# A change to a kernel

A Trainium2 kernel in raw Bass. Each change is traced through the code before it is run; then its result is given, and at the end why.

## The inputs

From the reference program:

~~~python
kernel_name = 'mk_adaln_ffn_d1_seqx_r4_4272a4'
~~~

The reference program's inputs, by name, type and shape:

~~~text
x: float32 [128, 64, 1024]
cond_128: float32 [128, 128]
L0_cond_W0: float32 [128, 128]
L0_cond_b0: float32 [128]
L0_cond_W1: float32 [128, 128]
L0_cond_b1: float32 [128]
L0_cond_W2: float32 [128, 8]
L0_cond_b2: float32 [8]
L0_cond_weight: float32 [8, 64, 64, 1]
L0_cond_bias_k: float32 [8, 64]
L0_ffn_router_weight: float32 [64, 1024]
L0_ffn_router_bias: float32 [64]
L0_ffn_expert_bias: float32 [64, 1024]
~~~

## The kernel

This version passes the check below. Parts that the changes do not touch are left out, as marked.

~~~python
import concourse.bass as bass
from concourse import mybir
from contextlib import ExitStack
FP32 = mybir.dt.float32
ALU = mybir.AluOpType
ACT = mybir.ActivationFunctionType
AX = mybir.AxisListType
P = 128
Q = 32
NQ = P // Q
B, C, H = 128, 64, 1024
K = 8
NE = 64
TOP = 8
D = 128
PAIR = P // C
NJ = B // PAIR
OT = 4
GT = 8
NG = NJ // GT
# ... lines 21 to 26 stand in the diff
GS = C // (OS * NQ)
SLOTS = 26
EARLY = NJ // 2
HG = GT // 2
UNITS = [(0, HG), (HG, HG)] + [(GT * g, GT) for g in range(1, NG)]
# ... lines 32 to 37 stand in the diff
    w_koi = weight.rearrange("k o i u -> k o (i u)")
    ctx = ExitStack()
    with ctx:
        def sb(name, shape):
            return ctx.enter_context(nc.sbuf_tensor(name, shape, FP32))
        def banks(name, n=1):
            return ctx.enter_context(nc.psum_tensor(name, [P, n * BANK], FP32))
        def sem(name):
            return ctx.enter_context(nc.semaphore(name))
        x_sb = sb("x_sb", [P, SLOTS, H])
        xT_sb = sb("xT_sb", [P, 2, HB // 2, GT, Q])
        out_sb = sb("out_sb", [P, OT, H])
        experts_sb = sb("experts_sb", [P, H])
        zp_sb = sb("zp_sb", [P, GT, P])
        z_halves = sb("z_halves", [P, GT, 2, NE])
        z_sb = z_halves[:, :, 0, :]
# ... lines 54 to 59 left out
        inv_sums = sb("inv_sums", [P, 2, GT])
        w_inv = sb("w_inv", [P, GT])
        w_sum = sb("w_sum", [P, KEEP])
        out_bias = sb("out_bias", [P, KEEP])
        sT_sb = sb("sT_sb", [P, GT, P])
        aT_own = sb("aT_own", [P, OWN, C])
# ... lines 66 to 75 stand in the diff
        w2_sb = sb("w2_sb", [D, K])
        att_shifted, att_exp = sb("att_shifted", [B, K]), sb("att_exp", [B, K])
# ... lines 78 to 90 stand in the diff
        sT_closing = xT_sb[:, 0].rearrange("p c t r -> p (c t r)")[:, 0:2 * GT * P].rearrange("p (w t n) -> p w t n", w=2, t=GT)
        p_ps = banks("p_ps", NQ)
        out_ps = [banks("out_ps0", HH), banks("out_ps1", HH)]
# ... lines 94 to 104 stand in the diff
        mats_loaded = sem("mats_loaded")
        router_loaded, rb_loaded = sem("router_loaded"), sem("rb_loaded")
        experts_loaded = sem("experts_loaded")
        x_loaded = [sem(f"x_loaded{s}") for s in range(SLOTS)]
        stored = [sem(f"stored{k}") for k in range(OT)]
# ... lines 110 to 120 stand in the diff
        late_done, late_kept = sem("late_done"), sem("late_kept")
        xT_ready = [sem("xT_low_ready"), sem("xT_high_ready")]
        half_done, zp_done, zp_kept = sem("half_done"), sem("zp_done"), sem("zp_kept")
        z_done, z_halves_kept, z_kept = sem("z_done"), sem("z_halves_kept"), sem("z_kept")
        logits_done, logits_kept = sem("logits_done"), sem("logits_kept")
        logit_bias_ready, logit_bias_scaled = sem("logit_bias_ready"), sem("logit_bias_scaled")
        shifted_ready, exp_ready = sem("shifted_ready"), sem("exp_ready")
        shares_ready = sem("shares_ready")
        sT_done, sT_kept = sem("sT_done"), sem("sT_kept")
        head, chain = sem("head"), sem("chain")
        out_bias_ready, aT_own_ready = sem("out_bias_ready"), sem("aT_own_ready")
        out_begun, out_done, out_kept = sem("out_begun"), sem("out_done"), sem("out_kept")
        def ring_parts(start, n, size):
            at = start % size
            cut = min(n, size - at)
            return [(at, 0, cut)] + ([(0, cut, n)] if cut < n else [])
        TAIL = FIRST[NG - 2]
# ... lines 138 to 145 stand in the diff
            return out_ps[1][:] if g == 1 else p_high if g == NG - 1 else sT_ps
        def scores_of(u):
            return scores[:, HG:GT] if u == 1 else scores[:, 0:UNITS[u][1]]
        def unit_of(j):
            return j // HG if j < GT else j // GT + 1
        def first_bank(j, half):
            at = BANK * ((2 * j + half + 1) % 3)
# ... lines 153 to 167 stand in the diff
                sp.dma_start(w_rows[Q * q:Q * q + Q].rearrange("p f i -> p (f i)"),
                             w_koi.rearrange("k (s q f) i -> q (k s) (f i)", s=OS, q=NQ)[q]).then_inc(mats_loaded, 16)
            sp.dma_start(bias_rows, bias_k.unsqueeze(1).to_broadcast([K, OS, C])).then_inc(mats_loaded, 16)
            for j in range(PAIR, GT + HG):
                load_x(j)
            for p in range(PAIR):
# ... lines 174 to 184 stand in the diff
                sp.wait_ge(zp_done, b + 1)
                for j in range(SLOTS - GT + HG * b, SLOTS - GT + HG * (b + 1)):
                    load_x(j)
            for j in range(NJ):
                sp.wait_ge(out_kept, j + 1)
                if j < NJ - PAIR:
                    sp.dma_start(out_tiles[j], out_sb[:, j % OT, :]).then_inc(stored[j % OT], 16)
                else:
                    sp.dma_start(out_tiles[j][:, 0:BANK], out_sb[:, j % OT, 0:BANK]).then_inc(stored[j % OT], 16)
                    sp.wait_ge(last_kept, j - NJ + PAIR + 1)
                    sp.dma_start(out_tiles[j][:, BANK:H], out_sb[:, j % OT, BANK:H]).then_inc(stored[j % OT], 16)
                if j % PAIR == PAIR - 1:
                    for k in range(j - PAIR + 1, j + 1):
                        if k + SLOTS < NJ:
                            sp.wait_ge(out_done, k + 1)
                            load_x(k + SLOTS)
            for k in range(OT):
                sp.wait_ge(stored[k], 16 * (NJ // OT) + (16 if k >= OT - PAIR else 0))
        @block.gpsimd
        def _(pool):
            pool.memset(ident[:], 0.0).then_inc(consts_set, 1)
            pool.wait_ge(consts_set, 1)
# ... lines 207 to 212 stand in the diff
                    pool.wait_ge(logits_kept, u)
                pool.tensor_tensor(logit_bias[:, 0:n], ab_all[:, start:start + n].unsqueeze(2).to_broadcast([P, n, NE]),
                                   r_sum.unsqueeze(1).to_broadcast([P, n, NE]), ALU.mult).then_inc(logit_bias_scaled, 1)
# ... lines 216 to 239 stand in the diff
            def keep_zp(g):
                act.wait_ge(zp_done, g + 2)
                act.wait_ge(z_done, g + 1)
                nc.scalar.activation(zp_sb[:].rearrange("p t (q r) -> p q t r", q=NQ),
                                     p_ps[:].rearrange("p (q n) -> p q n", q=NQ)[:, :, 0:Q * GT].rearrange("p q (t r) -> p q t r", t=GT),
                                     ACT.Copy).then_inc(zp_kept, 1)
            def keep_z(g):
                act.wait_ge(z_done, g + 2)
                act.wait_ge(logits_done, g + 1)
                nc.scalar.activation(z_halves[:], z_ps.rearrange("p (t s e) -> p t s e", t=GT, s=2), ACT.Copy).then_inc(z_halves_kept, 1)
            def keep_sT(g, part):
                act.wait_ge(sT_done, 2 * g + part + 1)
                if 1 <= g < NG - 2:
                    act.wait_ge(out_done, FIRST[g])
                tiles = slice(GT // 2 * part, GT // 2 * (part + 1))
                nc.scalar.activation(sT_of(g)[:, tiles], sT_bank(g).rearrange("p (t n) -> p t n", t=GT)[:, tiles], ACT.Copy).then_inc(sT_kept, 1)
            def exponentials(u):
                act.wait_ge(shifted_ready, u + 1)
                nc.scalar.activation(scores_of(u), scores_of(u), ACT.Exp).then_inc(exp_ready, 1)
            def keep_out(j):
                cols = slice(0, BANK if j >= NJ - PAIR else H)
# ... lines 261 to 268 stand in the diff
            def keep_pair(g, pair):
                keep_out(FIRST[g] + 2 * pair)
                keep_out(FIRST[g] + 2 * pair + 1)
            def keep_mats(tiles, first, h, done, kept):
                act.wait_ge(done, 1)
# ... lines 274 to 323 stand in the diff
            keep_sT(1, 0)
            keep_sT(1, 1)
            keep_z(2)
            keep_pair(1, 0)
# ... lines 328 to 356 left out
        def _(dve):
            def turn_pair(g, half, pair):
                j, t = FIRST[g] + 2 * pair, 2 * pair
                if pair == 0 and g >= 2:
                    dve.wait_ge((half_done, zp_done)[half], g - 1 + 2 * half)
                if half == 0:
                    for k in (j, j + 1):
                        dve.wait_ge(x_loaded[k % SLOTS], 16 * (k // SLOTS + 1))
                last = nc.vector.transpose(xT_sb[:, half, :, t:t + 2, :].rearrange("p c t r -> p t c r"),
                                           x_sb[:, j % SLOTS:j % SLOTS + 2, H // 2 * half:H // 2 * (half + 1)].rearrange("p t (c r) -> p t c r", r=Q))
                if pair == GT // 2 - 1:
                    last.then_inc(xT_ready[half], 1)
            def turn(g, half):
                for pair in range(GT // 2):
                    turn_pair(g, half, pair)
            def keep_first(j):
# ... lines 373 to 385 stand in the diff
            nc.vector.tensor_scalar(att_shifted[:], att_ps, att_max[:, 0:1], None, ALU.subtract).then_inc(net_dve, 1)
            dve.wait_ge(net_act, 3)
            nc.vector.tensor_reduce(att_total[:], att_exp[:], AX.X, ALU.add).then_inc(net_dve, 1)
            dve.wait_ge(net_dve, 4)
            nc.vector.reciprocal(att_inv[:], att_total[:]).then_inc(net_dve, 1)
            dve.wait_ge(net_dve, 5)
# ... lines 392 to 408 stand in the diff
                n = UNITS[u][1]
                logits = first_logit_ps[u] if u < 2 else logit_ps
                dve.wait_ge(logit_bias_ready, u + 1)
                dve.wait_ge(logits_done, u + 1)
                nc.vector.tensor_tensor(scores_of(u), logits[:, 0:NE * n].rearrange("p (t e) -> p t e", t=n), logit_bias[:, 0:n],
                                        ALU.add).then_inc(logits_kept, 1)
            def softmax(u):
                start, n = UNITS[u]
                now, kept = scores_of(u), shares[:, 1:n + 1]
                def step(m):
                    dve.wait_ge(chain, STEPS * u + m)
                dve.wait_ge(logits_kept, u + 1)
                nc.vector.tensor_reduce(row_max[:, 0:n], now, AX.X, ALU.max).then_inc(head, 1)
# ... lines 422 to 429 stand in the diff
                    last = nc.vector.max(top8[:, k, :], now[:, k, :])
                last.then_inc(chain, 1)
                step(2)
                nc.vector.tensor_reduce(sums[:, 1, 0:n], top8[:, 0:n], AX.X, ALU.add).then_inc(chain, 1)
                if u >= 1:
                    dve.wait_ge(sT_done, max(1, 2 * u - 2))
                for k in range(n):
                    last = nc.vector.match_replace(shares[:, k + 1, :], top8[:, k, :], now[:, k, :], 0.0)
                last.then_inc(chain, 1)
# ... lines 439 to 443 left out
                if start + n > KEEP:
                    dve.wait_ge(out_kept, start + n - KEEP)
                nc.vector.tensor_tensor(w_inv[:, 0:n], sums[:, 0, 0:n], inv_sums[:, 1, 0:n], ALU.mult)
                for at, a, b in ring_parts(start, n, KEEP):
                    last = nc.vector.tensor_tensor(w_sum[:, at:at + b - a], sums[:, 1, a:b], inv_sums[:, 0, a:b], ALU.mult)
                last.then_inc(chain, 1)
# ... lines 450 to 453 left out
                for at, a, b in ring_parts(start, n, KEEP):
                    last = nc.vector.tensor_tensor(out_bias[:, at:at + b - a], w_sum[:, at:at + b - a], ab_all[:, start + a:start + b], ALU.mult)
                last.then_inc(out_bias_ready, 1)
# ... lines 457 to 459 left out
                    dve.wait_ge(out_done, start + n - OWN)
                for k in range(n):
                    last = nc.vector.scalar_tensor_tensor(aT_own[:, (start + k) % OWN, :], ident_pair[:], w_inv[:, k:k + 1],
                                                          aT_all[:, start + k, :], ALU.mult, ALU.add)
# ... lines 464 to 479 stand in the diff
                    turn(g + 2, 0)
                    turn(g + 2, 1)
            for j in range(NJ - PAIR, NJ):
                dve.wait_ge(stored[j % OT], 16 * (j // OT))
                dve.wait_ge(out_done, j + 1)
                nc.vector.tensor_scalar(out_sb[:, j % OT, BANK:H], out_bank(j)[:, BANK:H], w_sum[:, j % KEEP:j % KEEP + 1],
                                        out_bias[:, j % KEEP:j % KEEP + 1], ALU.mult, ALU.add).then_inc(last_kept, 1)
        @block.tensor
        def _(pe):
            def make_half(g, half, part=slice(0, HB // 4)):
# ... lines 490 to 500 stand in the diff
                    for q in range(NQ):
# ... lines 502 to 508 stand in the diff
                if part.stop == HB // 4:
                    last.then_inc((half_done, zp_done)[half], 1)
            def make_z(g):
                pe.wait_ge(zp_kept, g + 2)
                for t in range(GT):
                    last = nc.tensor.transpose(z_ps[:, P * t:P * t + P], zp_sb[:, t, :], ident[:])
                last.then_inc(z_done, 1)
            def make_sT(g):
                pe.wait_ge(shares_ready, g + 2)
                for t in range(GT):
                    last = nc.tensor.transpose(sT_bank(g)[:, P * t:P * t + P], shares[:, t:t + 2, :].rearrange("p t e -> p (t e)"), ident[:])
                    if (t + 1) % (GT // 2) == 0:
                        last.then_inc(sT_done, 1)
            def make_logits(u):
                start, n = UNITS[u]
                into = first_logit_ps[u] if u < 2 else logit_ps
                pe.wait_ge(z_kept, u + 1)
                for t in range(n):
                    for b in range(PAIR):
                        rows = slice(C * b, C * b + C)
                        last = nc.tensor.matmul(into[rows, NE * t:NE * t + NE], aT_all[rows, start + t, :],
                                                z_sb[rows, (start + t) % GT, :], start=True, stop=True)
# ... lines 531 to 538 stand in the diff
                    for c in range(HC // 2):
# ... lines 540 to 558 stand in the diff
                for t in range(HG):
                    last = nc.tensor.transpose(first_sT_ps[:, P * t:P * t + P], shares[:, t:t + 2, :].rearrange("p t e -> p (t e)"), ident[:])
                last.then_inc(sT_done, 1)
            def make_mats(tiles, done):
                for f in range(GS):
                    for q in range(NQ):
                        for p in range(PAIR):
                            at = BANK * (q % 2) + P * f
                            last = nc.tensor.matmul(out_ps[q // 2][C * p:C * p + C, at:at + P],
                                                    w_rows[Q * q:Q * q + Q, f, :], att_diag[Q * q:Q * q + Q, p, :, tiles],
                                                    start=True, stop=True, tile_position=(Q * q, C * p))
                last.then_inc(done, 1)
            def out_turn(g, k, turn):
                j = FIRST[g] + k
                s, into, sT = j % SLOTS, out_bank(j), sT_of(g)
                own, own_low, own_high = j % OWN, (k + 1) % GT if g >= 1 else k - k % HG + (k + 1) % HG, k
                if turn == 0:
# ... lines 576 to 582 stand in the diff
                        pe.wait_ge(logits_kept, NG + 1)
                        pe.wait_ge(sT_kept, 2 * (NG - 1))
                    elif j in (TAIL + 7, TAIL + 8):
# ... lines 586 to 592 stand in the diff
                first, last = turn == 0, turn == 1
                low, high = slice(0, C), slice(C, P)
                to_a, to_b = slice(BANK * turn, BANK * turn + BANK), slice(BANK - BANK * turn, 2 * BANK - BANK * turn)
                nc.tensor.matmul(into[low, to_a], aT_own[low, own, :], x_sb[low, s, to_a],
                                 start=first, stop=last)
                nc.tensor.matmul(into[low, to_b], sT[high, own_high, low], experts_sb[high, to_b],
                                 start=first, stop=last)
                nc.tensor.matmul(into[high, to_a], sT[low, own_low, high], experts_sb[low, to_a],
                                 start=first, stop=last)
                done = nc.tensor.matmul(into[high, to_b], aT_own[high, own, :], x_sb[high, s, to_b],
                                        start=first, stop=last)
                done.then_inc(out_done if last else out_begun, 1)
            def out_pair(g, pair):
                for turn in range(2):
                    for k in (2 * pair, 2 * pair + 1):
                        out_turn(g, k, turn)
            pe.wait_ge(consts_set, 3)
            pe.wait_ge(cond_loaded, 16)
            nc.tensor.transpose(condT_ps, cond_sb, ident[:]).then_inc(net_pe, 1)
            pe.wait_ge(net_loaded[0], 32)
            nc.tensor.matmul(h1_ps, b0_row, ones[0:1, 0:B], start=True, stop=False)
            pe.wait_ge(net_dve, 1)
            nc.tensor.matmul(h1_ps, w0_sb, condT_sb, start=False, stop=True).then_inc(net_pe, 1)
            pe.wait_ge(net_loaded[1], 32)
# ... lines 617 to 626 stand in the diff
            nc.tensor.matmul(att_ps, h2T_sb, w2_sb[:], start=False, stop=True).then_inc(net_pe, 1)
            turn_first(0)
            pe.wait_ge(net_dve, 6)
# ... lines 630 to 663 stand in the diff
            pe.wait_ge(out_kept, 3)
            make_first_sT(1)
            make_half(1, 1, slice(HB // 8, HB // 4))
            out_turn(0, 4, 0)
            out_turn(0, 5, 0)
            make_z(1)
# ... lines 670 to 682 stand in the diff
            make_logits(3)
            out_pair(1, 1)
            for g in range(3, NG - 1):
                make_half(g, 0)
                out_pair(g - 2, 2)
                make_half(g, 1)
                out_pair(g - 2, 3)
                pe.wait_ge(zp_kept, g + 2)
# ... lines 691 to 698 left out
            pe.wait_ge(zp_kept, NG + 1)
# ... lines 700 to 706 left out
            pe.wait_ge(out_kept, TAIL + 4)
# ... lines 708 to 732 left out
~~~

## The check

Each version is built for the chip and then run in the instruction-level simulator with its race detector on. The run must end, and the outputs must be finite and agree with the reference within bounds. A version can fail by a data race, a semaphore race, a deadlock, NaN or inf, wrong values, a read of memory that it has not written, or a refusal by the build. The simulator fills memory that was never written with NaN and refuses most reads of bytes that still belong to an earlier tile.

## Change 1, to the kernel above

~~~diff
--- before.py
+++ after.py
@@ -21,6 +21,7 @@
 FIRST = [GT * g for g in range(NG)]
 HB = H // Q
 HC = H // P
+RB = HB + NQ - 1
 BANK = 512
 HH = H // BANK
 OS = 4
@@ -32,6 +33,7 @@
 OWN = 12
 KEEP = 16
 STEPS = 8
+R_STEPS = 5
 def adaln_ffn_kernel(nc, x, cond, w0, b0, w1, b1, w2, b2, weight, bias_k, router, router_bias, expert_bias, out):
     x_tiles = x.rearrange("b c h -> (b c) h").rearrange("(j p) h -> j p h", p=P)
     out_tiles = out.rearrange("b c h -> (b c) h").rearrange("(j p) h -> j p h", p=P)
@@ -66,10 +68,9 @@
         aT_all = sb("aT_all", [P, NJ, C])
         row_terms = sb("row_terms", [P, 2 * NE + NJ])
         r_sum, rb_all, ab_all = row_terms[:, 0:NE], row_terms[:, NE:2 * NE], row_terms[:, 2 * NE:]
-        rT4 = sb("rT4", [P, NQ, HC, NE])
+        rT4 = sb("rT4", [P, RB, NE])
         ident = sb("ident", [P, P])
         ident_pair = sb("ident_pair", [P, C])
-        r_total = sb("r_total", [NE, 1])
         ones = sb("ones", [P, P])
         act_warm = sb("act_warm", [P, 1])
         own_slice = sb("own_slice", [P, OS])
@@ -78,13 +79,13 @@
         att_max, att_total, att_inv = sb("att_max", [B, 1]), sb("att_total", [B, 1]), sb("att_inv", [B, 1])
         cond_sb, condT_sb, w0_sb, w1_sb, h1T_sb, h2T_sb, wide = [out_sb[:, 0, P * n:P * n + P] for n in range(7)]
         att_wide = wide.rearrange("b (q k s) -> b q k s", q=NQ, k=K)
-        router_sb = out_sb[0:NE, 1, :]
-        rT_sb = out_sb[:, 2, 0:HC * NE].rearrange("p (c e) -> p c e", c=HC)
+        router4 = xT_sb[:, 1].rearrange("p c t r -> p (c t r)")[:, 0:NE // Q * RB * Q].rearrange("p (s h) -> p s h", s=NE // Q)
+        r_parts = sT_sb[0:Q].rearrange("p t n -> p (t n)")[:, 0:HB // 2 * NE].rearrange("p (b e) -> p b e", e=NE)
         att_diag = out_sb[:, 2, HC * NE:].rearrange("p (a s j) -> p a s j", a=PAIR, s=OS)
         w_rows = out_sb[:, 3, 0:GS * C].rearrange("p (f i) -> p f i", f=GS)
         bias_rows = out_sb[0:Q, 3, GS * C:GS * C + C]
-        first_xT = [x_sb[:, SLOTS - GT + HG * b:SLOTS - GT + HG * (b + 1), :].rearrange("p t h -> p (t h)")
-                    .rearrange("p (c t n) -> p c t n", c=HC, t=HG) for b in range(2)]
+        first_xT = x_sb[:, SLOTS - GT:SLOTS - HG, :].rearrange("p t h -> p (t h)").rearrange("p (c t n) -> p c t n", c=HC, t=HG)
+        next_xT = x_sb[:, SLOTS - HG:SLOTS, :].rearrange("p t h -> p (t h)").rearrange("p (b t r) -> p b t r", b=HB, t=HG)
         rows_free = scores[0:1].rearrange("p t e -> p (t e)")
         b0_row, b1_row, b2_row, rb_row = (rows_free[:, 0:D], rows_free[:, D:2 * D], rows_free[:, 2 * D:2 * D + K],
                                           rows_free[:, 3 * D:3 * D + NE])
@@ -94,11 +95,11 @@
         z_ps, logit_ps, sT_ps = p_ps[:, 0:2 * BANK], p_ps[:, BANK:2 * BANK], p_ps[:, 2 * BANK:4 * BANK]
         condT_ps, h1_ps = out_ps[0][:, 0:B], out_ps[0][:, BANK:BANK + B]
         h2_ps, att_ps = out_ps[1][:, 0:B], out_ps[1][:, BANK:BANK + K]
-        attT_ps, rT_ps = out_ps[0][:, 0:B], p_ps[:, 0:BANK]
-        terms_ps = p_ps[:, 3 * BANK + P * PAIR:3 * BANK + P * PAIR + 3 * NE].rearrange("p (f e) -> p f e", f=3)
-        first_zp_ps = [p_ps[:, 3 * BANK + P * PAIR * b:3 * BANK + P * PAIR * (b + 1)] for b in range(2)]
-        first_z_ps = [out_ps[1][:, P * PAIR * b:P * PAIR * (b + 1)] for b in range(2)]
-        first_logit_ps = [out_ps[1][:, BANK + NE * HG * b:BANK + NE * HG * (b + 1)] for b in range(2)]
+        attT_ps = out_ps[0][:, 0:B]
+        terms_ps = p_ps[:, 0:3 * NE].rearrange("p (f e) -> p f e", f=3)
+        first_zp_ps = p_ps[:, 3 * BANK:3 * BANK + P * PAIR]
+        first_z_ps, next_z_ps = out_ps[1][:, 0:P * PAIR], out_ps[1][:, 0:P * HG]
+        first_logit_ps = [out_ps[1][:, BANK:BANK + NE * HG], p_ps[:, 0:NE * HG]]
         first_sT_ps = out_ps[0][:, 0:P * HG]
         cond_loaded = sem("cond_loaded")
         net_loaded = [sem(f"net_loaded{layer}") for layer in range(3)]
@@ -110,11 +111,12 @@
         consts_set = sem("consts_set")
         net_pe, net_act, net_dve = sem("net_pe"), sem("net_act"), sem("net_dve")
         diag_ready = sem("diag_ready")
-        rT_done, rT_kept = sem("rT_done"), sem("rT_kept")
-        rT4_loaded = sem("rT4_loaded")
+        sides_set = sem("sides_set")
+        rT4_ready = sem("rT4_ready")
+        next_ready = sem("next_ready")
         r_total_ready = sem("r_total_ready")
         first_done, first_kept = sem("first_done"), [sem("first_kept_dve"), sem("first_kept_act")]
-        small_done, small_kept = sem("small_done"), sem("small_kept")
+        terms_done, small_kept = sem("terms_done"), sem("small_kept")
         last_kept = sem("last_kept")
         dve_consts = sem("dve_consts")
         early_done, early_kept = sem("early_done"), sem("early_kept")
@@ -138,8 +140,9 @@
         p_low, p_high = p_ps[:, 0:HH * BANK], p_ps[:, HH * BANK:2 * HH * BANK]
         even, odd = out_ps[0][:], out_ps[1][:]
         TAIL_HOME = [even, odd, p_low, p_high, even, odd, p_low, even] + 2 * [odd, p_high, p_low, even]
+        FIRST_HOME = [even, odd, even, odd, even, odd, p_high, even]
         def out_bank(j):
-            return TAIL_HOME[j - TAIL] if j >= TAIL else (even, odd)[j % 2]
+            return TAIL_HOME[j - TAIL] if j >= TAIL else FIRST_HOME[j] if j < GT else (even, odd)[j % 2]
         def sT_of(g):
             return sT_closing[:, g - NG + 2] if g >= NG - 2 else sT_sb[:]
         def sT_bank(g):
@@ -153,15 +156,18 @@
             return p_ps[:, at:at + BANK]
         def first_half(j, half):
             chunks = slice(HC // 2 * half, HC // 2 * (half + 1))
-            return first_xT[j // HG][:, chunks, j % HG, :], first_bank(j, half).rearrange("p (c n) -> p c n", n=P)
+            return first_xT[:, chunks, j, :], first_bank(j, half).rearrange("p (c n) -> p c n", n=P)
+        def load_router(engine, q):
+            engine.dma_start(router4[Q * q:Q * q + Q, :, Q * (NQ - 1 - q):Q * (NQ - 1 - q) + H],
+                             router.rearrange("(s e) h -> e s h", e=Q)).then_inc(router_loaded, 16)
         block = ctx.enter_context(nc.Block())
         @block.sync
         def _(sp):
             def load_x(j):
                 sp.dma_start(x_sb[:, j % SLOTS, :], x_tiles[j]).then_inc(x_loaded[j % SLOTS], 16)
             sp.dma_start(cond_sb, cond).then_inc(cond_loaded, 16)
-            sp.dma_start(w0_sb, w0).then_inc(net_loaded[0], 16)
-            sp.dma_start(router_sb, router).then_inc(router_loaded, 16)
+            for q in range(NQ // 2):
+                load_router(sp, q)
             for j in range(PAIR):
                 load_x(j)
             for q in range(NQ):
@@ -174,11 +180,6 @@
                 sp.dma_start(experts_sb[C * p:C * p + C, :], expert_bias).then_inc(experts_loaded, 16)
             for j in range(GT + HG, 2 * GT):
                 load_x(j)
-            sp.wait_ge(rT_kept, 1)
-            for b in range(NQ):
-                for q in range(NQ):
-                    sp.dma_start(rT4[Q * q:Q * q + Q, b].rearrange("p c e -> p (c e)"),
-                                 rT_sb[Q * b:Q * b + Q].rearrange("p c e -> p (c e)")).then_inc(rT4_loaded, 16)
             for j in range(2 * GT, SLOTS - GT):
                 load_x(j)
             for b in range(2):
@@ -207,6 +208,13 @@
             pool.affine_select(out=ident[:], in_=ident[:], compare_op=ALU.not_equal, fill=1.0, base=0,
                                pattern=[[-1, P]], channel_multiplier=1).then_inc(consts_set, 1)
             pool.memset(ones[:], 1.0).then_inc(consts_set, 1)
+            pool.wait_ge(consts_set, 3)
+            pool.wait_ge(rT4_ready, 2)
+            pool.tensor_tensor(r_parts, rT4[0:Q, NQ - 1:NQ - 1 + HB // 2, :], rT4[0:Q, NQ - 1 + HB // 2:RB, :], ALU.add).then_inc(r_total_ready, 1)
+            for k in range(1, R_STEPS):
+                n = HB >> (k + 1)
+                pool.wait_ge(r_total_ready, k)
+                pool.tensor_tensor(r_parts[:, 0:n], r_parts[:, 0:n], r_parts[:, n:2 * n], ALU.add).then_inc(r_total_ready, 1)
             pool.wait_ge(small_kept, 1)
             for u, (start, n) in enumerate(UNITS):
                 if u >= 1:
@@ -216,24 +224,32 @@
                 pool.wait_ge(logit_bias_scaled, u + 1)
                 pool.tensor_tensor(logit_bias[:, 0:n], logit_bias[:, 0:n], rb_all.unsqueeze(1).to_broadcast([P, n, NE]),
                                    ALU.add).then_inc(logit_bias_ready, 1)
-                if start >= GT:
-                    pool.wait_ge(z_halves_kept, start // GT)
-                    pool.tensor_tensor(z_sb, z_sb, z_halves[:, :, 1, :], ALU.add).then_inc(z_kept, 1)
+                if u >= 1:
+                    tiles = slice(start % GT, start % GT + n)
+                    pool.wait_ge(z_halves_kept, u)
+                    pool.tensor_tensor(z_sb[:, tiles], z_sb[:, tiles], z_halves[:, tiles, 1, :], ALU.add).then_inc(z_kept, 1)
         @block.scalar
         def _(act):
             def keep_first(j):
                 act.wait_ge(first_done, 2 * j + 2)
                 into, bank = first_half(j, 1)
                 nc.scalar.activation(into, bank, ACT.Copy).then_inc(first_kept[1], 1)
-            def keep_first_zp(b):
-                act.wait_ge(zp_done, b + 1)
-                if b >= 1:
-                    act.wait_ge(z_done, b)
-                nc.scalar.activation(zp_sb[:, 0:PAIR, :].rearrange("p t n -> p (t n)"), first_zp_ps[b], ACT.Copy).then_inc(zp_kept, 1)
-            def keep_first_z(b):
-                act.wait_ge(z_done, b + 1)
-                nc.scalar.activation(z_sb[:, HG * b:HG * b + HG].rearrange("p (s t) e -> p t s e", s=2),
-                                     first_z_ps[b].rearrange("p (t s e) -> p t s e", t=PAIR, s=2), ACT.Copy).then_inc(z_kept, 1)
+            def keep_first_zp():
+                act.wait_ge(zp_done, 1)
+                nc.scalar.activation(zp_sb[:, 0:PAIR, :].rearrange("p t n -> p (t n)"), first_zp_ps, ACT.Copy).then_inc(zp_kept, 1)
+            def keep_next_zp():
+                act.wait_ge(zp_done, 2)
+                act.wait_ge(z_done, 1)
+                nc.scalar.activation(zp_sb[:, 0:HG].rearrange("p t (q r) -> p q t r", q=NQ),
+                                     p_ps[:].rearrange("p (q n) -> p q n", q=NQ)[:, :, 0:Q * HG].rearrange("p q (t r) -> p q t r", t=HG),
+                                     ACT.Copy).then_inc(zp_kept, 1)
+            def keep_first_z():
+                act.wait_ge(z_done, 1)
+                nc.scalar.activation(z_sb[:, 0:HG].rearrange("p (s t) e -> p t s e", s=2),
+                                     first_z_ps.rearrange("p (t s e) -> p t s e", t=PAIR, s=2), ACT.Copy).then_inc(z_kept, 1)
+            def keep_next_z():
+                act.wait_ge(z_done, 2)
+                nc.scalar.activation(z_halves[:, HG:GT], next_z_ps.rearrange("p (t s e) -> p t s e", t=HG, s=2), ACT.Copy).then_inc(z_halves_kept, 1)
             def keep_first_sT(b):
                 act.wait_ge(sT_done, b + 1)
                 nc.scalar.activation(sT_sb[:, HG * b:HG * b + HG].rearrange("p t n -> p (t n)"), first_sT_ps, ACT.Copy).then_inc(sT_kept, 1)
@@ -261,8 +277,6 @@
                 act.wait_ge(out_bias_ready, unit_of(j) + 1)
                 if j >= OT:
                     act.wait_ge(stored[j % OT], 16 * (j // OT))
-                if j == 2:
-                    act.wait_ge(rT4_loaded, 16 * NQ * NQ)
                 act.wait_ge(out_done, j + 1)
                 nc.scalar.activation(out_sb[:, j % OT, cols], out_bank(j)[:, cols], ACT.Identity, bias=out_bias[:, j % KEEP:j % KEEP + 1],
                                      scale=w_sum[:, j % KEEP:j % KEEP + 1]).then_inc(out_kept, 1)
@@ -274,50 +288,47 @@
                 nc.scalar.activation(aT_all[:, tiles, :].rearrange("p j (s f) -> p f s j", s=OS)[:, 2 * GS * h:2 * GS * (h + 1)],
                                      out_ps[h][:].rearrange("p (f s j) -> p f s j", s=OS, j=EARLY)[:, :, :, tiles.start - first:tiles.stop - first],
                                      ACT.Copy).then_inc(kept, 1)
-            act.dma_start(w2_sb[:], w2).then_inc(net_loaded[2], 16)
             act.dma_start(b0_row, b0.unsqueeze(0)).then_inc(net_loaded[0], 16)
+            act.dma_start(w0_sb, w0).then_inc(net_loaded[0], 16)
+            for q in range(NQ // 2, NQ):
+                load_router(act, q)
             act.dma_start(w1_sb, w1).then_inc(net_loaded[1], 16)
             act.dma_start(b1_row, b1.unsqueeze(0)).then_inc(net_loaded[1], 16)
-            act.dma_start(b2_row, b2.unsqueeze(0)).then_inc(net_loaded[2], 16)
             act.wait_ge(consts_set, 3)
             nc.scalar.activation(act_warm[:], ones[:, 0:1], ACT.Gelu)
+            act.dma_start(w2_sb[:], w2).then_inc(net_loaded[2], 16)
+            act.dma_start(b2_row, b2.unsqueeze(0)).then_inc(net_loaded[2], 16)
             act.dma_start(rb_row, router_bias.unsqueeze(0)).then_inc(rb_loaded, 16)
             act.wait_ge(net_pe, 2)
             nc.scalar.activation(h1T_sb, h1_ps, ACT.Gelu).then_inc(net_act, 1)
             act.wait_ge(net_pe, 3)
             nc.scalar.activation(h2T_sb, h2_ps, ACT.Gelu).then_inc(net_act, 1)
             nc.scalar.activation(act_warm[:], ones[:, 0:1], ACT.Exp)
-            act.wait_ge(rT_done, 1)
-            nc.scalar.activation(rT_sb, rT_ps.rearrange("p (c e) -> p c e", c=HC), ACT.Copy).then_inc(rT_kept, 1)
             act.wait_ge(net_dve, 3)
             nc.scalar.activation(att_exp[:], att_shifted[:], ACT.Exp).then_inc(net_act, 1)
-            for j in range(3):
+            for j in range(HG):
                 keep_first(j)
             for h in range(HH):
                 keep_mats(slice(0, GT), 0, h, early_done, early_kept)
-            nc.scalar.activation(row_terms[:].rearrange("p (f e) -> p f e", e=NE), terms_ps, ACT.Copy).then_inc(small_kept, 1)
-            keep_first(3)
-            keep_first(4)
             for h in range(HH):
                 keep_mats(slice(GT, EARLY), 0, h, early_done, early_kept)
-            keep_first_zp(0)
-            keep_first(5)
-            keep_first_z(0)
-            keep_first(6)
+            keep_first_zp()
+            act.wait_ge(terms_done, 1)
+            nc.scalar.activation(row_terms[:].rearrange("p (f e) -> p f e", e=NE), terms_ps, ACT.Copy).then_inc(small_kept, 1)
+            keep_first_z()
             exponentials(0)
-            keep_first(7)
             for h in range(HH):
                 keep_mats(slice(EARLY, NJ), EARLY, h, late_done, late_kept)
-            keep_first_zp(1)
+            keep_next_zp()
             keep_first_sT(0)
-            keep_first_z(1)
+            keep_next_z()
             keep_pair(0, 0)
             exponentials(1)
             keep_pair(0, 1)
             keep_first_sT(1)
             keep_zp(1)
+            keep_z(1)
             keep_pair(0, 2)
-            keep_z(1)
             keep_pair(0, 3)
             exponentials(2)
             keep_zp(2)
@@ -373,13 +384,27 @@
                 dve.wait_ge(first_done, 2 * j + 1)
                 into, bank = first_half(j, 0)
                 nc.vector.tensor_copy(into, bank).then_inc(first_kept[0], 1)
+            def turn_router(part):
+                nc.vector.transpose(rT4[:, :, Q * part:Q * part + Q], router4[:, part].rearrange("p (b r) -> p b r", r=Q)).then_inc(rT4_ready, 1)
+            def turn_next(pair):
+                j = HG + 2 * pair
+                for k in (j, j + 1):
+                    dve.wait_ge(x_loaded[k], 16)
+                nc.vector.transpose(next_xT[:, :, 2 * pair:2 * pair + 2, :].rearrange("p c t r -> p t c r"),
+                                    x_sb[:, j:j + 2, :].rearrange("p t (c r) -> p t c r", r=Q)).then_inc(next_ready, 1)
+            for q in range(NQ):
+                if q < NQ - 1:
+                    nc.vector.memset(router4[Q * q:Q * q + Q, :, 0:Q * (NQ - 1 - q)], 0.0).then_inc(sides_set, 1)
+                if q > 0:
+                    nc.vector.memset(router4[Q * q:Q * q + Q, :, H + Q * (NQ - 1 - q):RB * Q], 0.0).then_inc(sides_set, 1)
             dve.wait_ge(consts_set, 2)
             nc.vector.tensor_reduce(own_slice[:], ident[:].rearrange("p (q s) -> p s q", s=OS), AX.X, ALU.add).then_inc(dve_consts, 1)
             nc.vector.tensor_reduce(ident_pair[:], ident[:].rearrange("p (a c) -> p c a", a=PAIR), AX.X, ALU.add).then_inc(dve_consts, 1)
             dve.wait_ge(net_pe, 1)
             nc.vector.tensor_copy(condT_sb, condT_ps).then_inc(net_dve, 1)
-            dve.wait_ge(router_loaded, 16)
-            nc.vector.tensor_reduce(r_total[:], router_sb, AX.X, ALU.add).then_inc(r_total_ready, 1)
+            dve.wait_ge(sides_set, 2 * NQ - 2)
+            dve.wait_ge(router_loaded, 16 * NQ)
+            turn_router(0)
             dve.wait_ge(net_pe, 4)
             nc.vector.tensor_reduce(att_max[:], att_ps, AX.X, ALU.max).then_inc(net_dve, 1)
             dve.wait_ge(net_dve, 2)
@@ -392,17 +417,16 @@
             nc.vector.tensor_scalar(att_wide,
                                     att_exp[:].unsqueeze(1).unsqueeze(3).to_broadcast([B, NQ, K, OS]),
                                     att_inv[:, 0:1], None, ALU.mult).then_inc(net_dve, 1)
+            turn_router(1)
             keep_first(0)
             dve.wait_ge(net_pe, 5)
             dve.wait_ge(dve_consts, 2)
             nc.vector.tensor_tensor(att_diag, attT_ps.rearrange("r (j a) -> r a j", a=PAIR).unsqueeze(2).to_broadcast([P, PAIR, OS, NJ]),
                                     own_slice[:].unsqueeze(1).unsqueeze(3).to_broadcast([P, PAIR, OS, NJ]), ALU.mult).then_inc(diag_ready, 1)
-            for j in range(1, 5):
+            for j in range(1, HG):
                 keep_first(j)
-            turn_pair(1, 0, 0)
-            turn_pair(1, 1, 0)
-            keep_first(5)
-            keep_first(6)
+            for pair in range(HG // 2):
+                turn_next(pair)
             dve.wait_ge(early_kept, 2 * HH)
             dve.wait_ge(small_kept, 1)
             def begin(u):
@@ -422,8 +446,6 @@
                 dve.wait_ge(head, u + 1)
                 nc.vector.tensor_tensor(now, now, row_max[:, 0:n].unsqueeze(2).to_broadcast([P, n, NE]),
                                         ALU.subtract).then_inc(shifted_ready, 1)
-                if u == 0:
-                    keep_first(GT - 1)
                 dve.wait_ge(exp_ready, u + 1)
                 nc.vector.tensor_reduce(sums[:, 0, 0:n], now, AX.X, ALU.add).then_inc(chain, 1)
                 for k in range(n):
@@ -464,16 +486,24 @@
                 last.then_inc(aT_own_ready, 1)
             begin(0)
             softmax(0)
+            turn_pair(1, 0, 0)
             turn_pair(1, 0, 1)
             turn_pair(1, 0, 2)
             begin(1)
             turn_pair(1, 0, 3)
-            for pair in range(1, GT // 2):
-                turn_pair(1, 1, pair)
+            turn(1, 1)
             softmax(1)
             turn(2, 0)
             turn(2, 1)
-            for g in range(1, NG):
+            begin(2)
+            softmax(2)
+            turn(3, 0)
+            begin(3)
+            turn(3, 1)
+            softmax(3)
+            turn(4, 0)
+            turn(4, 1)
+            for g in range(3, NG):
                 begin(g + 1)
                 softmax(g + 1)
                 if g + 2 < NG:
@@ -490,11 +520,12 @@
                 pe.wait_ge(xT_ready[half], g)
                 if half == 0:
                     if g == 1:
-                        pe.wait_ge(rT4_loaded, 16 * NQ * NQ)
-                        pe.wait_ge(zp_kept, 2)
+                        pe.wait_ge(logits_kept, 2)
                     else:
                         pe.wait_ge(z_kept, g + 1)
                         pe.wait_ge(logits_kept, g + 1)
+                    if g == 2:
+                        pe.wait_ge(out_kept, GT - 1)
                     if g >= 3:
                         pe.wait_ge(sT_kept, 2 * (g - 1))
                 for m in range(HB // 4)[part]:
@@ -502,7 +533,7 @@
                         for s in range(2):
                             block_of_h = HB // 2 * half + 2 * m + s
                             last = nc.tensor.matmul(p_ps[NE * s:NE * s + NE, BANK * q:BANK * q + Q * GT],
-                                                    rT4[Q * q:Q * q + Q, block_of_h % NQ, block_of_h // NQ, :],
+                                                    rT4[Q * q:Q * q + Q, block_of_h + NQ - 1 - q, :],
                                                     xT_sb[Q * q:Q * q + Q, half, 2 * m + s].rearrange("p t r -> p (t r)"),
                                                     start=(half == 0 and m == 0), stop=(half == 1 and m == HB // 4 - 1),
                                                     tile_position=(Q * q, NE * s))
@@ -531,8 +562,6 @@
                 last.then_inc(logits_done, 1)
             def turn_first(j):
                 pe.wait_ge(x_loaded[j], 16)
-                if j == 1:
-                    pe.wait_ge(rT_kept, 1)
                 for half in range(2):
                     if 2 * j + half >= 3:
                         pe.wait_ge(first_kept[1 - half], j - 1 + half)
@@ -540,19 +569,40 @@
                         at = P * (HC // 2 * half + c)
                         last = nc.tensor.transpose(first_bank(j, half)[:, P * c:P * c + P], x_sb[:, j, at:at + P], ident[:])
                     last.then_inc(first_done, 1)
-            def make_first_zp(b):
+            def make_first_zp():
+                pe.wait_ge(rT4_ready, 2)
                 for half in range(2):
-                    pe.wait_ge(first_kept[half], HG * (b + 1))
+                    pe.wait_ge(first_kept[half], HG)
                 for c in range(HC):
                     for s in range(2):
-                        last = nc.tensor.matmul(first_zp_ps[b][NE * s:NE * s + NE, :], rT_sb[:, c, :],
-                                                first_xT[b][:, c, PAIR * s:PAIR * (s + 1), :].rearrange("p t n -> p (t n)"),
+                        last = nc.tensor.matmul(first_zp_ps[NE * s:NE * s + NE, :], rT4[:, NQ * c + NQ - 1, :],
+                                                first_xT[:, c, PAIR * s:PAIR * (s + 1), :].rearrange("p t n -> p (t n)"),
                                                 start=(c == 0), stop=(c == HC - 1))
                 last.then_inc(zp_done, 1)
-            def make_first_z(b):
-                pe.wait_ge(zp_kept, b + 1)
+            def make_next_zp(part):
+                if part.start == 0:
+                    pe.wait_ge(next_ready, HG // 2)
+                    pe.wait_ge(zp_kept, 1)
+                    pe.wait_ge(small_kept, 1)
+                for m in range(HB // 2)[part]:
+                    for q in range(NQ):
+                        for s in range(2):
+                            block_of_h = 2 * m + s
+                            last = nc.tensor.matmul(p_ps[NE * s:NE * s + NE, BANK * q:BANK * q + Q * HG],
+                                                    rT4[Q * q:Q * q + Q, block_of_h + NQ - 1 - q, :],
+                                                    next_xT[Q * q:Q * q + Q, block_of_h].rearrange("p t r -> p (t r)"),
+                                                    start=(m == 0), stop=(m == HB // 2 - 1), tile_position=(Q * q, NE * s))
+                if part.stop == HB // 2:
+                    last.then_inc(zp_done, 1)
+            def make_first_z():
+                pe.wait_ge(zp_kept, 1)
                 for t in range(PAIR):
-                    last = nc.tensor.transpose(first_z_ps[b][:, P * t:P * t + P], zp_sb[:, t, :], ident[:])
+                    last = nc.tensor.transpose(first_z_ps[:, P * t:P * t + P], zp_sb[:, t, :], ident[:])
+                last.then_inc(z_done, 1)
+            def make_next_z():
+                pe.wait_ge(zp_kept, 2)
+                for t in range(HG):
+                    last = nc.tensor.transpose(next_z_ps[:, P * t:P * t + P], zp_sb[:, t, :], ident[:])
                 last.then_inc(z_done, 1)
             def make_first_sT(b):
                 pe.wait_ge(shares_ready, b + 1)
@@ -576,7 +626,7 @@
                     pe.wait_ge(aT_own_ready, unit_of(j) + 1)
                     pe.wait_ge(sT_kept, 2 * g + (1 if k + (g > 0) < HG and g < NG - 1 else 2))
                     if j == 1:
-                        pe.wait_ge(logits_kept, 2)
+                        pe.wait_ge(z_halves_kept, 1)
                     if j == GT + 1:
                         pe.wait_ge(sT_kept, 4)
                     if j in (TAIL + 2, TAIL + 3):
@@ -586,7 +636,9 @@
                         pe.wait_ge(out_kept, j - 2)
                     elif j >= TAIL + 4:
                         pe.wait_ge(out_kept, j - 3)
-                    elif j >= 2:
+                    elif j in (GT - 1, GT):
+                        pe.wait_ge(out_kept, GT - 3 if j == GT - 1 else GT)
+                    elif j >= 2 and j != GT - 2:
                         pe.wait_ge(out_kept, j - 1)
                 else:
                     pe.wait_ge(out_begun, j + 1)
@@ -617,10 +669,6 @@
             nc.tensor.matmul(h2_ps, b1_row, ones[0:1, 0:B], start=True, stop=False)
             pe.wait_ge(net_act, 1)
             nc.tensor.matmul(h2_ps, w1_sb, h1T_sb, start=False, stop=True).then_inc(net_pe, 1)
-            pe.wait_ge(router_loaded, 16)
-            for c in range(HC):
-                last = nc.tensor.transpose(rT_ps[:, NE * c:NE * c + NE], router_sb[:, P * c:P * c + P], ident[0:NE, 0:NE])
-            last.then_inc(rT_done, 1)
             pe.wait_ge(net_loaded[2], 32)
             nc.tensor.matmul(att_ps, ones[0:1, 0:B], b2_row, start=True, stop=False)
             pe.wait_ge(net_act, 2)
@@ -630,34 +678,35 @@
             nc.tensor.transpose(attT_ps, wide, ident[:]).then_inc(net_pe, 1)
             turn_first(1)
             turn_first(2)
-            pe.wait_ge(r_total_ready, 1)
-            nc.tensor.matmul(terms_ps[:, 0], r_total[:].to_broadcast([NE, P]), ident[0:NE, 0:NE], start=True, stop=True)
+            turn_first(3)
+            pe.wait_ge(mats_loaded, 16 * (NQ + 1))
+            pe.wait_ge(diag_ready, 1)
+            make_mats(slice(0, EARLY), early_done)
+            make_first_zp()
+            pe.wait_ge(r_total_ready, R_STEPS)
+            nc.tensor.matmul(terms_ps[:, 0], ones[0:Q, :], r_parts[:, 0], start=True, stop=True)
             pe.wait_ge(rb_loaded, 16)
             nc.tensor.matmul(terms_ps[:, 1], ones[0:1, :], rb_row, start=True, stop=True)
-            pe.wait_ge(mats_loaded, 16 * (NQ + 1))
-            pe.wait_ge(diag_ready, 1)
             for p in range(PAIR):
-                nc.tensor.matmul(terms_ps[C * p:C * p + C, 2], bias_rows, att_diag[0:Q, p, 0, :], start=True, stop=True, tile_position=(0, C * p))
-            make_mats(slice(0, EARLY), early_done)
-            turn_first(3)
-            turn_first(4)
-            pe.wait_ge(small_kept, 1)
-            make_first_zp(0)
-            turn_first(5)
+                last = nc.tensor.matmul(terms_ps[C * p:C * p + C, 2], bias_rows, att_diag[0:Q, p, 0, :], start=True, stop=True, tile_position=(0, C * p))
+            last.then_inc(terms_done, 1)
             pe.wait_ge(early_kept, 2 * HH)
-            make_first_z(0)
-            turn_first(6)
+            make_first_z()
+            make_next_zp(slice(0, 3))
             make_logits(0)
-            turn_first(7)
+            make_next_zp(slice(3, 5))
             pe.wait_ge(logits_kept, 1)
             make_mats(slice(EARLY, NJ), late_done)
-            make_first_zp(1)
+            make_next_zp(slice(5, HB // 2))
             pe.wait_ge(late_kept, HH)
             make_first_sT(0)
-            make_first_z(1)
+            make_next_z()
+            pe.wait_ge(experts_loaded, 16 * PAIR)
+            out_turn(0, 0, 0)
+            out_turn(0, 1, 0)
             make_logits(1)
-            pe.wait_ge(experts_loaded, 16 * PAIR)
-            out_pair(0, 0)
+            out_turn(0, 0, 1)
+            out_turn(0, 1, 1)
             make_half(1, 0)
             out_pair(0, 1)
             make_half(1, 1, slice(0, HB // 8))
@@ -670,13 +719,13 @@
             out_turn(0, 4, 1)
             out_turn(0, 5, 1)
             out_turn(0, 6, 0)
+            out_turn(0, 6, 1)
+            make_logits(2)
             out_turn(0, 7, 0)
-            make_logits(2)
-            out_turn(0, 6, 1)
+            make_half(2, 0)
             out_turn(0, 7, 1)
-            make_half(2, 0)
             make_half(2, 1)
-            pe.wait_ge(out_kept, GT)
+            pe.wait_ge(out_kept, GT - 2)
             make_sT(1)
             make_z(2)
             out_pair(1, 0)
~~~

### Trace

1. The hunks, in order.
- Constants: `RB` = 32+3 = 35, `R_STEPS` = 5.
- Buffers: `rT4` becomes [P,35,64]; `r_total` goes.
- Aliases: `router4` in `xT_sb[:,1]`, `r_parts` in `sT_sb[0:32]`, `first_xT` in x slots 18..21, `next_xT` in slots 22..25.
- PSUM: `terms_ps` in p bank 0, `first_zp_ps` in p bank 3, `next_z_ps` in out_ps[1] bank 0, `first_logit_ps[1]` in p bank 0.
- Semaphores: `sides_set`, `rT4_ready`, `next_ready`, `terms_done` arrive; the rT ones go.
- `FIRST_HOME` puts tile 6 in `p_high`.
- SP/ACT DMAs: router in four loads on two queues; the rT4 DMAs go.
- Pool: a tree sum of the router, and a z add from unit 1 on.
- ACT: first/next keeps, reordered.
- DVE: memsets, `turn_router`, `turn_next`, reordered units.
- PE: `make_next_zp`, `make_next_z`, new waits, reordered start.

2. Space. `rT4` grows from 8192 to 8960 bytes. The printed large buffers give x 106496 + xT 32768 + out 16384 + experts, zp, z_halves, sT 16384 + aT_own 3072 + aT_all 16384 + row_terms 768 + rT4 8960 + ident, ident_pair, ones 1280 = 202496. The left-out lines 54 to 59 must hold scores, shares, logit_bias and small ones. At the sizes their indices need (2048+2304+2048, plus about 700 with the other small tiles) the total is about 209600. The usable space is about 208 KiB, so it fits on that reading.

3. Does `router4` have every byte written before the transpose? Its row per slot is 35*32 = 1120. Quadrant q gets data at 32(3-q)..+1024. For q=0 the left memset is 0:96 and the data end at 1120. For q=3 the data are 0:1024 and the right memset is 1024:1120. There are 3+3 = 6 memsets, and `dve.wait_ge(sides_set, 2 * NQ - 2)` waits for 6. Four DMAs give 64, met by `router_loaded, 16 * NQ`. Memsets and DMAs are disjoint. Closed.

4. Is the index into `rT4` right? A 32x32 block transpose gives rT4[32q+r, b, 32·part+e] = router[32·part+e, 32(b-3+q)+r]. Block h is therefore at b = h+3-q, which is what `block_of_h + NQ - 1 - q` says. For `rT4[:, NQ * c + NQ - 1, :]`, quadrant q holds block 4c+q, so partition p is h = 128c+p, the order that the PE transposes give `first_xT`. The highest index is 31+3 = 34 < 35.

5. The Pool sum. Quadrant 0 holds all blocks at 3..34. Step 0 adds 3:19 to 19:35; then n = 8, 4, 2, 1 for k = 1..4, each behind `r_total_ready, k`. Five increments match `R_STEPS`. `ones[0:Q, :]` against `r_parts[:, 0]` sums the 32 rows onto 128 partitions. Pool touches SBUF only. Does ACT overwrite `r_parts` through `keep_first_sT(0)` too early? ACT has passed `act.wait_ge(terms_done, 1)`, set by a later PE matmul; the Trainium skill says matmuls complete in program order.

6. Are the reused aliases free? `turn(1, 1)` overwrites `router4` after `begin(0)`, whose `logits_done` follows PE's `rT4_ready, 2`; both transposes were finished. `out_sb` no longer holds rT, so the dropped `rT4_loaded` wait in `keep_out(2)` has nothing to guard. `att_diag` and `w_rows` are last read by the late mats, before any `out_done`. `rb_row` lies in `scores`, but the terms matmul precedes `make_logits(0)`, which `begin(0)` needs. Slots 18..21 reload after `zp_done` 1 and 22..25 after 2; these are the increments after the last reads of `first_xT` and `next_xT`.

7. First banks. Sequence indices 0..7 use banks 1,2,0,1,2,0,1,2. Bank 0 is last kept with index 5; `make_first_zp` waits `first_kept` 4 on both engines before the terms write bank 0. `make_next_zp` writes columns 0:128 of all four banks: bank 0 is guarded by `small_kept, 1`, bank 3 by `zp_kept, 1`, banks 1 and 2 by `first_kept`. Within bank q only row tile 32q writes, and s picks separate quadrants, each started at m=0 and stopped at m=15. Do the row-tile and `first_mm` warnings bite? Other work between the parts of `make_next_zp` goes to `out_ps`, so no group's bits are cleared.

8. Next-unit values. `turn_next` gives token r of quadrant q at [block, tile, r]. `keep_next_zp` places it at `(q r)`, and `next_z_ps` splits (t s e). ACT writes `z_halves[:, 4:8]`; Pool adds the odd-block half into `z_sb[:, 4:8]`. `make_logits(1)` reads indices 4..7 after `z_kept` 2. The two incrementers of `z_kept` are ordered: Pool's follows `z_halves_kept` 1, after `z_done` 2, after PE has waited `z_kept` 1. Next, `keep_z(1)` raises `z_halves_kept` to 2, which is unit 2's wait.

9. out_ps at the start. `make_first_z` follows `early_kept` 4; the late mats follow `z_kept` 1 and `logits_kept` 1; `make_first_sT(0)` and `make_next_z` follow `late_kept` 2. Tile 0 in out_ps[0] waits `sT_kept` 1. Tile 1 in out_ps[1] waits `z_halves_kept, 1`. Logits 1 go to p bank 0 after `zp_kept` 2, and `make_half(1,0)` waits `logits_kept, 2`.

10. Tile 6 in p banks 2,3 has no `out_kept` wait. Who read them last? `keep_zp(1)`, and `make_z(1)` waited `zp_kept` 3 just earlier. `z_ps` and `logit_ps` use banks 0,1. `make_half(2,0)` needs `out_kept` 7, so tile 6 is evacuated. Tile 7 (even) waits `out_kept` 5, tile 4; tile 8 waits 8, tile 7; tile 9 waits 8, past tile 5. `make_sT(1)` in the odd bank pair needs tile 5: `out_kept, GT - 2` = 6. `out_turn(0,6,1)` changes row tile in a bank, after `out_begun` 7.

11. Can the new order block? PE reaches `make_logits(1)` needing Pool's `z_kept` 2; ACT runs `keep_next_z` before `keep_pair(0,0)`, so this resolves. `make_half(1,0)` needs `turn_pair(1,0,3)`, behind `begin(1)`, whose logits are already issued. ACT runs `keep_z(1)` before `keep_pair(0,2)`; `make_z(1)` needs `out_kept` only up to 4, and `zp_kept` 3. `make_half(2,0)` needs `out_kept` 7; `out_turn(0,6,1)` and `make_logits(2)` come before it. `keep_out(7)` then needs `out_turn(0,7,1)`, after that half, with no cycle.

12. DVE later. `softmax(2)` needs `exponentials(2)`, after `keep_pair(0,3)`; reachable. `turn(3,0)` needs `half_done` 2 and tiles 24..31, loaded after `out_kept` 6. `begin(3)` needs `make_logits(3)`, after `out_pair(1,0)`, whose `aT_own_ready` 3 and `shares_ready` 3 come from `softmax(2)`. `turn(3,1)` needs `zp_done` 4, already met. `softmax(3)` needs `out_done` 12, from `out_pair(1,1)`. ACT lines 328 to 356 are left out, but `begin(3)` only moves ahead of `turn(3,1)`. From g=3 the old loop resumes with begin(4).

13. Weighing. No fault was found. The riskiest new access is tile 6 in `p_high`, without an `out_kept` wait of its own. It is closed before by `pe.wait_ge(zp_kept, g + 2)` in `make_z(1)` and after by `pe.wait_ge(out_kept, GT - 1)`. The remaining doubt is the space total and the left-out ACT lines. The forecast is a pass.

Verdict before the run: it passes the check (chance of passing: 88 in 100).

### Result

The version passed the check. It also gave the right result on a Trainium2 chip.

## Why change 1 passed

A near version failed with a data race:

~~~text
RaceCondition: Serialization hazard (Pool instruction with Q7 core 2 writing SBUF partitions 32-47 then Pool instruction with Q7 core 0 writing SBUF partitions 32-47): the earlier instruction is Pool instruction #8 and engine Pool is only synchronized with Pool instructions through #5 when the current instruction issues; two Q7 cores both reading, or both writing, the same 16 SBUF partitions at the same time can corrupt data and hang the Pool engine (seen on trn2 hardware). Make the Pool engine wait for the earlier instruction's completion before it issues the current one.
Earlier instruction:
[cut]
~~~

From that version to this one:

~~~diff
--- before.py
+++ after.py
@@ -97,5 +97,5 @@
         h2_ps, att_ps = out_ps[1][:, 0:B], out_ps[1][:, BANK:BANK + K]
         attT_ps = out_ps[0][:, 0:B]
-        terms_ps = p_ps[:, 3 * BANK + P * PAIR:3 * BANK + P * PAIR + 3 * NE].rearrange("p (f e) -> p f e", f=3)
+        terms_ps = p_ps[:, 0:3 * NE].rearrange("p (f e) -> p f e", f=3)
         first_zp_ps = p_ps[:, 3 * BANK:3 * BANK + P * PAIR]
         first_z_ps, next_z_ps = out_ps[1][:, 0:P * PAIR], out_ps[1][:, 0:P * HG]
@@ -209,9 +209,5 @@
                                pattern=[[-1, P]], channel_multiplier=1).then_inc(consts_set, 1)
             pool.memset(ones[:], 1.0).then_inc(consts_set, 1)
-            for q in range(NQ):
-                if q < NQ - 1:
-                    pool.memset(router4[Q * q:Q * q + Q, :, 0:Q * (NQ - 1 - q)], 0.0).then_inc(sides_set, 1)
-                if q > 0:
-                    pool.memset(router4[Q * q:Q * q + Q, :, H + Q * (NQ - 1 - q):RB * Q], 0.0).then_inc(sides_set, 1)
+            pool.wait_ge(consts_set, 3)
             pool.wait_ge(rT4_ready, 2)
             pool.tensor_tensor(r_parts, rT4[0:Q, NQ - 1:NQ - 1 + HB // 2, :], rT4[0:Q, NQ - 1 + HB // 2:RB, :], ALU.add).then_inc(r_total_ready, 1)
@@ -397,4 +393,9 @@
                 nc.vector.transpose(next_xT[:, :, 2 * pair:2 * pair + 2, :].rearrange("p c t r -> p t c r"),
                                     x_sb[:, j:j + 2, :].rearrange("p t (c r) -> p t c r", r=Q)).then_inc(next_ready, 1)
+            for q in range(NQ):
+                if q < NQ - 1:
+                    nc.vector.memset(router4[Q * q:Q * q + Q, :, 0:Q * (NQ - 1 - q)], 0.0).then_inc(sides_set, 1)
+                if q > 0:
+                    nc.vector.memset(router4[Q * q:Q * q + Q, :, H + Q * (NQ - 1 - q):RB * Q], 0.0).then_inc(sides_set, 1)
             dve.wait_ge(consts_set, 2)
             nc.vector.tensor_reduce(own_slice[:], ident[:].rearrange("p (q s) -> p s q", s=OS), AX.X, ALU.add).then_inc(dve_consts, 1)
~~~

The easiest place to break was zeroing the sides of `router4`, which needs operands starting at partitions 32, 64 and 96. By the mapping that the message shows, Pool's Q7 cores are counted from an operand's start partition. So a Pool memset starting at 32 puts core 0 on partitions 32-47, which a 128-partition Pool operation starting at 0 gives to core 2.

The near version ran those memsets on Pool directly after `pool.memset(ones[:], 1.0)`, with no wait between. The message names core 2 writing 32-47, then core 0 writing 32-47. The pair is likely the `ones` memset or the `affine_select` on `ident`, then a `router4[Q * q:Q * q + Q, ...]` memset with q = 1.

Here the memsets are `nc.vector.memset(router4[...` on DVE. The added Pool work, `r_parts` and `rT4[0:Q, ...]`, starts at partition 0, so its cores keep the same partitions as the constant-setting operations. `pool.wait_ge(consts_set, 3)` also orders it behind those. DVE waits `sides_set, 2 * NQ - 2` = 6 before transposing. Moving the memsets without adding the wait, or the reverse, is not run. The rule comes from the message; the Trainium skill's GPSIMD page agrees that consecutive Pool instructions are no barrier between cores.

The trace in hindsight. The forecast was right. Steps 3 and 5 came nearest: they checked the six memsets and the five-step Pool sum, but not which Q7 cores write which partitions, the risk that the near run exposed. Step 12 is false in "tiles 24..31, loaded after `out_kept` 6": tiles 24 and 25 sit in slots 24 and 25 and load after `zp_done` 2; tiles 26..31 load in pairs, after `out_kept` 2, 4 and 6. The space doubt in step 2, which guessed sizes of left-out buffers, and the ordering doubt in step 12, over left-out ACT lines, are settled by the pass.

To carry over. When small fills or partition-sliced work are placed on Pool, work out which Q7 core serves each 16 partitions from every operand's start, and require a completion wait or an explicit drain where two unsynchronized Pool instructions have different cores both reading, or both writing, the same 16 partitions.
